# A change to a kernel

A Trainium2 kernel in Tile for eight cores. Each change is traced through the code before it is run; then its result is given, and at the end why.

## The inputs

From the reference program:

~~~python
kernel_name = 'mk_adaln_d1_jaxref_r4_683526'
~~~

The reference program's inputs, by name, type and shape, before any split over the cores:

~~~text
L0_attn_hidden_states: bfloat16 [8, 512, 256]
L0_attn_Wq: bfloat16 [256, 256]
L0_attn_Wk_down: bfloat16 [64, 256]
L0_attn_Wv_down: bfloat16 [64, 256]
L0_attn_q_to_latent: bfloat16 [16, 16, 64]
L0_attn_v_up: bfloat16 [16, 64, 16]
L0_attn_Wout: bfloat16 [256, 256]
L0_ffn_gate_w: bfloat16 [16, 256]
L0_ffn_up_w: bfloat16 [16, 1024, 256]
L0_ffn_up_b: bfloat16 [16, 1024]
L0_ffn_gw: bfloat16 [16, 1024, 256]
L0_ffn_gb: bfloat16 [16, 1024]
L0_ffn_down_w: bfloat16 [16, 256, 1024]
L0_ffn_down_b: bfloat16 [16, 256]
L0_ffn_sh_gate_w: bfloat16 [512, 256]
L0_ffn_sh_up_w: bfloat16 [512, 256]
L0_ffn_sh_down_w: bfloat16 [256, 512]
L0_c: bfloat16 [8, 256]
L0_wmod: bfloat16 [256, 1536]
~~~

## The kernel

This version passes the check below.

~~~python
from contextlib import ExitStack
import numpy as np
from concourse import mybir
import concourse.bass as bass
from concourse.libnrt import CoreAddress, get_dma_mask_from_physical, logical_to_physical_core_id
AF = mybir.ActivationFunctionType
ALU = mybir.AluOpType
AX = mybir.AxisListType
BF = mybir.dt.bfloat16
F16 = mybir.dt.float16
F32 = mybir.dt.float32
I32 = mybir.dt.int32
G8 = [list(range(8))]
NP = 4
LIMIT = 55.0
GRID = [-90.0, -17.0, -8.0, -4.0, -2.0, -1.0, 0.0, 0.25, 0.5, 0.75, 1.0, 1.25, 1.5, 2.0, 4.0, 8.0, 17.5]
def input_shard_spec():
    c = ("core_a", "core_b", "hbm")
    return {
        "L0_attn_hidden_states": (c, None, None),
        "L0_c": (c, None),
        "L0_ffn_up_w": (c, None, None),
        "L0_ffn_up_b": (c, None),
        "L0_ffn_gw": (c, None, None),
        "L0_ffn_gb": (c, None),
        "L0_ffn_down_w": (c, None, None),
        "L0_ffn_down_b": (c, None),
    }
def _pack(cols, dt):
    off, parts, o = {}, [], 0
    for n, a in cols.items():
        off[n] = (o, a.shape[1])
        o += a.shape[1]
        parts.append(a)
    return np.ascontiguousarray(np.concatenate(parts, 1)).astype(dt), off
def _consts():
    p = np.arange(128)
    c, e, k = p // 32, (p // 16) % 2, p % 16
    e2, b2 = p // 64, p % 64
    early = {
    }
    early["hms"] = 0.125 * ((p // 16)[:, None] == np.arange(8)[None])
    early["hm"] = ((p // 16)[:, None] == np.arange(32)[None]).astype(float)
    h = {}
    h["comb"] = ((e[:, None] == e[None]) & (k[:, None] == k[None])).astype(float)
    h["combh"] = -0.5 * h["comb"]
    h["esum"] = ((e[:, None] == e[None]) & (c[:, None] == 0)).astype(float)
    h["tri"] = ((e2[:, None] == e2[None]) & (b2[:, None] < b2[None])).astype(float)
    h["blk1"] = (e2[:, None] == e2[None]).astype(float)
    h["iota"] = np.tile(np.arange(512.0)[None], (128, 1))
    h["sid"] = np.repeat((p[:, None] + 128 * np.arange(4)[None]), 64, axis=1).astype(float)
    s4 = np.zeros((128, 32))
    for r in range(4):
        s4[r] = (np.arange(32) // 16) == (r % 2)
    h["sel4"] = s4
    h["blkb"] = (64.0 * b2)[:, None]
    f = {}
    f["pick"] = ((c[:, None] == 0) & (k[:, None] == 0) & (e[:, None] == e2[None])).astype(float)
    hh = np.arange(16)
    f["selq"] = (p[:, None] == 32 * (hh // 8) + hh % 8).astype(float)
    f["selk"] = (p[:, None] == 64 + 32 * (hh // 8) + hh % 8).astype(float)
    g = np.array(GRID)
    w = g[1:] - g[:-1]
    dlo = np.concatenate([[g[0]], g[1:16] - g[:15]])
    dst = np.concatenate([[w[0]], w[1:] - w[:-1]])
    f["tab"] = np.stack([dlo[k], dst[k]], 1)
    f["thr0"] = g[k][:, None]
    f["kv"] = (k / 16.0)[:, None]
    f["stepv"] = np.tile(np.array([1.0 / 16**n for n in range(1, NP)])[None], (128, 1))
    return _pack(early, np.float32), _pack(h, np.float16), _pack(f, np.float32)
def kernel(tc, ins, outs):
    nc = tc.nc
    V, S, P, T = nc.vector, nc.scalar, nc.gpsimd, nc.tensor
    I = {k.replace("L0_attn_", "").replace("L0_ffn_", "").replace("L0_", ""): v for k, v in ins.items()}
    out = outs[0]
    (etab, eoff), (htab, hoff), (ftab, foff) = _consts()
    edram = nc.inline_tensor(etab)
    hdr = nc.inline_tensor(htab)
    fdr = nc.inline_tensor(ftab)
    pid = nc.gpsimd.partition_id()
    with (
        tc.sbuf_pool(name="w", bufs=1) as W,
        tc.sbuf_pool(name="wk", bufs=2) as K2,
        tc.sbuf_pool(name="ex", bufs=5) as EX,
        tc.sbuf_pool(name="sl", bufs=1) as K1,
        tc.sbuf_pool(name="gx", bufs=8) as GX,
        tc.psum_pool(name="sm", bufs=2) as PA,
        tc.psum_pool(name="cx", bufs=2) as PC,
        tc.tile_pool(name="dr", bufs=1, space=bass.MemoryType.DRAM) as DR,
        ExitStack() as late,
    ):
        early = ExitStack()
        PB = early.enter_context(tc.psum_pool(name="big", bufs=2))
        def big(dt=F32):
            return PB.tile([128, 2, 512], F32, name="big")
        def tp():
            return PA.tile([128, 1024], BF, name="tp", tag="sm")
        def acc(shape, name="acc"):
            return PA.tile(shape, F32, name=name, tag="sm")
        npair = [0]
        def pair():
            npair[0] += 1
            if npair[0] % 3:
                return bank()[:], bank()[:]
            a0 = PC.tile([128, 512], F32, name="cxa", tag="cx")
            a1 = PC.tile([128, 512], F32, name="cxb", tag="cx")
            return a0[:], a1[:]
        cT = W.tile([128, 2], BF, name="cT")
        mhalf = W.tile([128, 4], F32, name="mhalf")
        V.memset(mhalf[:], -0.5)
        S.activation(W.tile([1, 1], F32, name="warm")[:], mhalf[0:1, 0:1], AF.Exp)
        x = W.tile([128, 4, 256], BF, name="x")
        wmA = W.tile([128, 2, 512], BF, name="wmA")
        wmB = W.tile([128, 2, 1024], BF, name="wmB")
        wqT = W.tile([128, 2, 256], BF, name="wqT")
        wkn = W.tile([64, 256], BF, name="wkn")
        wvn = W.tile([64, 256], BF, name="wvn")
        ql = W.tile([128, 2, 64], BF, name="ql")
        vu = W.tile([64, 16, 16], BF, name="vu")
        woT = W.tile([128, 2, 256], BF, name="woT")
        won = W.tile([128, 2, 256], BF, name="won")
        xT = W.tile([128, 2, 512], BF, name="xT")
        gwb = W.tile([128, 2, 16], BF, name="gwb")
        gw2n = W.tile([2, 256], BF, name="gw2n")
        biT = W.tile([128, 2, 16], BF, name="biT")
        ctE = W.tile([128, etab.shape[1]], F32, name="ctE")
        ctH = W.tile([128, htab.shape[1]], F16, name="ctH")
        ctF = W.tile([128, ftab.shape[1]], F32, name="ctF")
        hs = I["hidden_states"][0].rearrange("(a p) d -> p a d", p=128)
        wmd = I["wmod"].rearrange("(k p) j -> p k j", p=128)
        nc.sync.dma_start(out=x[:], in_=hs)
        with nc.allow_non_contiguous_dma(reason="256 elements"):
            nc.scalar.dma_start(out=cT[:], in_=I["c"].rearrange("o (k p) -> p (o k)", p=128))
        nc.scalar.dma_start(out=wmA[:], in_=wmd[:, :, 0:512])
        nc.sync.dma_start(out=ql[:], in_=I["q_to_latent"].rearrange("h d l -> (h d) l").rearrange("(k p) l -> p k l", p=128))
        nc.sync.dma_start(out=wkn[:], in_=I["Wk_down"][:, :])
        nc.sync.dma_start_transpose(wqT[:], I["Wq"][:, :])
        nc.gpsimd.dma_start(out=vu[:], in_=I["v_up"].rearrange("h l d -> l h d"))
        nc.sync.dma_start(out=ctE[:], in_=edram[:])
        nc.sync.dma_start(out=wvn[:], in_=I["Wv_down"][:, :])
        nc.sync.dma_start(out=wmB[:], in_=wmd[:, :, 512:1536])
        nc.sync.dma_start_transpose(woT[:], I["Wout"][:, :])
        nc.sync.dma_start_transpose(gwb[:], I["gate_w"][:, :])
        nc.sync.dma_start(out=won[:], in_=I["Wout"].rearrange("(k p) h -> p k h", p=128))
        nc.sync.dma_start_transpose(xT[:], I["hidden_states"][0])
        def cf(n):
            if n in eoff:
                o, wd = eoff[n]
                return ctE[:, o:o + wd]
            o, wd = foff[n]
            return ctF[:, o:o + wd]
        def ch(n):
            o, wd = hoff[n]
            return ctH[:, o:o + wd]
        upT = [W.tile([128, 2, 1024], BF, name=f"upT{e}") for e in range(2)]
        gnT = [W.tile([128, 2, 1024], BF, name=f"gnT{e}") for e in range(2)]
        dnT = [W.tile([128, 8, 256], BF, name=f"dnT{e}") for e in range(2)]
        sgT = W.tile([128, 2, 512], BF, name="sgT")
        suT = W.tile([128, 2, 512], BF, name="suT")
        sdT = W.tile([128, 4, 256], BF, name="sdT")
        nc.sync.dma_start(out=ctF[:], in_=fdr[:])
        nc.sync.dma_start(out=ctH[:], in_=hdr[:])
        nc.sync.dma_start_transpose(sgT[:], I["sh_gate_w"][:, :])
        nc.sync.dma_start_transpose(suT[:], I["sh_up_w"][:, :])
        nc.sync.dma_start_transpose(sdT[:], I["sh_down_w"][:, :])
        nc.sync.dma_start_transpose(biT[:, 0:1, :], I["up_b"].rearrange("e (f p) -> (e f) p", p=128))
        nc.sync.dma_start_transpose(biT[:, 1:2, :], I["gb"].rearrange("e (f p) -> (e f) p", p=128))
        for e in range(2):
            nc.sync.dma_start_transpose(gnT[e][:], I["gw"][e])
            nc.sync.dma_start_transpose(upT[e][:], I["up_w"][e])
            nc.sync.dma_start_transpose(dnT[e][:], I["down_w"][e])
        dbB = W.tile([128, 512], BF, name="dbB")
        nc.sync.dma_start(out=dbB[:], in_=I["down_b"].rearrange("(o e) d -> o (e d)", o=1).to_broadcast([128, 512]))
        dd = DR.tile([4096, 256], BF, name="dd")
        idb = W.tile([128, 128], BF, name="idb")
        idf = W.tile([128, 128], F32, name="idf")
        P.memset(idb[:], 0.0)
        P.affine_select(out=idb[:], in_=idb[:], pattern=[[-1, 128]], compare_op=ALU.not_equal, fill=1.0, base=0, channel_multiplier=1)
        P.tensor_copy(idf[:], idb[:])
        onef = W.tile([128, 128], F32, name="onef")
        P.memset(onef[:], 1.0)
        cf32 = W.tile([128, 2], F32, name="cf32")
        V.tensor_copy(cf32[:], cT[:])
        ce = W.tile([128, 2], F32, name="ce")
        S.activation(ce[:], cf32[:], AF.Exp, scale=-1.0)
        V.tensor_scalar(ce[:], ce[:], 1.0, None, op0=ALU.add)
        V.reciprocal(ce[:], ce[:])
        scf = W.tile([128, 2], F32, name="scf")
        V.tensor_tensor(scf[:], cf32[:], ce[:], op=ALU.mult)
        scT = W.tile([128, 2, 2], BF, name="scT")
        V.tensor_copy(scT[:, :, 0], scf[:])
        V.tensor_tensor(scT[:, :, 1], scf[:], scT[:, :, 0], op=ALU.subtract)
        mod = W.tile([128, 12], F32, name="mod")
        modp = W.tile([128, 12], F32, name="modp")
        def modcols(lo, n, src):
            pm = acc([128, 12, 2])
            for j in range(n):
                for k in range(2):
                    T.matmul(pm[:, j, :], lhsT=src[:, k, j * 128:(j + 1) * 128], rhs=scT[:, k, :], start=(k == 0), stop=(k == 1))
            V.reduce_sum(mod[:, lo:lo + n], pm[:, 0:n, :], axis=AX.X)
            V.tensor_scalar(modp[:, lo:lo + n], mod[:, lo:lo + n], 1.0, None, op0=ALU.add)
        modcols(0, 4, wmA)
        def guard4(dst, src, half):
            V.tensor_scalar(half, src, 0.0, 0.5, op0=ALU.is_ge, op1=ALU.subtract)
            V.tensor_tensor(dst, src, half, op=ALU.mult)
            V.scalar_tensor_tensor(dst, dst, 0.125, half, op0=ALU.max, op1=ALU.mult)
        gaG = W.tile([128, 256], F32, name="gaG")
        sbB = W.tile([128, 256], F32, name="sbB")
        cbB = W.tile([128, 256], F32, name="cbB")
        gbG = W.tile([128, 256], F32, name="gbG")
        gb4 = W.tile([128, 256], F32, name="gb4")
        gbs = W.tile([128, 256], F32, name="gbs")
        scB = W.tile([128, 2, 2, 128], BF, name="scB")
        def row(lo, dst):
            pb_ = acc([128, 256])
            for i in range(4):
                T.matmul(pb_[:], lhsT=scB[:, i // 2, i % 2, :], rhs=wmB[:, i // 2, lo:lo + 256], start=(i == 0), stop=(i == 3))
            if dst is cbB:
                S.activation(dst[:], pb_[:], AF.Copy, bias=1.0)
            elif dst is sbB:
                S.copy(dst[:], pb_[:])
            else:
                gbt = K2.tile([128, 256], F32, name="gbt")
                guard4(dst[:], pb_[:], gbt[:])
        def late_gb():
            if True:
                gbt = K2.tile([128, 256], F32, name="gbt")
                P.tensor_scalar(gbt[:], gbs[:], 0.0, 0.5, op0=ALU.is_ge, op1=ALU.subtract)
                P.tensor_tensor(gbs[:], gbs[:], gbt[:], op=ALU.mult)
                P.tensor_scalar(gbs[:], gbs[:], 0.125, None, op0=ALU.max)
                P.tensor_tensor(gbG[:], gbs[:], gbt[:], op=ALU.mult)
        def late_cols():
            modcols(4, 6, wmB[:, :, 0:768])
            V.tensor_copy(scB[:], scT[:].unsqueeze(3).to_broadcast([128, 2, 2, 128]))
        def late_ga():
            row(0, gaG)
            V.scalar_tensor_tensor(wog[:], woT[:], 4.0, gaG[:].unsqueeze(1).to_broadcast([128, 2, 256]), op0=ALU.mult, op1=ALU.mult)
        def late_b():
            row(256, sbB)
            row(512, cbB)
        def late_sdg():
            P.tensor_scalar(gb4[:], gbG[:], 4.0, None, op0=ALU.mult)
            for f in range(4):
                P.tensor_tensor(sdg[:, f, :], sdT[:, f, :], gb4[:], op=ALU.mult)
        def transposed(dst, blocks, eng=None):
            t_ = tp()
            o = 0
            for b in blocks:
                rows, w_ = b.shape[0], b.shape[1]
                T.transpose(t_[0:w_, o:o + rows], b, idb[0:rows, 0:rows])
                o += rows
            n = blocks[0].shape[1]
            src = t_[0:n, 0:o]
            if eng is S:
                S.copy(dst, src)
            else:
                V.tensor_copy(dst, src)
        qlT = W.tile([64, 256], BF, name="qlT")
        wkf = W.tile([128, 2, 256], BF, name="wkf")
        wvf = W.tile([128, 2, 256], BF, name="wvf")
        transposed(qlT[:], [ql[:, k, :] for k in range(2)], S)
        for wn, rhs, dst in ((wkn, qlT[:], wkf), (wvn, vu[:].rearrange("p h d -> p (h d)"), wvf)):
            pf = big()[:, 0, :].rearrange("p (k n) -> p k n", k=2)
            for k in range(2):
                T.matmul(pf[:, k, :], lhsT=wn[:, k * 128:(k + 1) * 128], rhs=rhs, start=True, stop=True)
            S.copy(dst[:], pf)
        def ln_stats(src, n, mv, rs):
            for a in range(n):
                st = K2.tile([128, 6], F32, name="st")
                V.bn_stats(st[:], src(a))
                V.bn_aggr(mv[:, a, :], st[:])
            V.tensor_scalar(rs, mv[:, 0:n, 1], 1e-5, None, op0=ALU.add)
            P.tensor_tensor(rs, rs, mhalf[:, 0:n], op=ALU.pow)
        mv1 = W.tile([128, 4, 2], F32, name="mv1")
        rs1 = W.tile([128, 4], F32, name="rs1")
        ln_stats(lambda a: x[:, a, :], 4, mv1, rs1[:])
        xn = W.tile([128, 4, 256], BF, name="xn")
        for a in range(4):
            V.tensor_scalar(xn[:, a, :], x[:, a, :], mv1[:, a, 0:1], rs1[:, a:a + 1], op0=ALU.subtract, op1=ALU.mult)
        hT = W.tile([128, 2, 512], BF, name="hT")
        tph = tp()
        for k in range(2):
            for a in range(4):
                T.transpose(tph[:, k * 512 + a * 128:k * 512 + (a + 1) * 128], xn[:, a, k * 128:(k + 1) * 128], idb[:])
        V.tensor_scalar(hT[:, 0, :], tph[:, 0:512], modp[:, 2:3], mod[:, 0:1], op0=ALU.mult, op1=ALU.add)
        S.activation(hT[:, 1, :], tph[:, 512:1024], AF.Identity, scale=modp[:, 3:4], bias=mod[:, 1:2])
        QT = W.tile([128, 2, 512], BF, name="QT")
        KT = W.tile([128, 2, 512], BF, name="KT")
        def proj(wt, oc, ps_):
            for k in range(2):
                T.matmul(ps_[:], lhsT=wt[:, k, oc * 128:(oc + 1) * 128], rhs=hT[:, k, :], start=(k == 0), stop=(k == 1))
            return ps_[:]
        def cxt():
            return PC.tile([128, 512], F32, name="cxp", tag="cx")
        S.copy(QT[:, 0, :], proj(wqT, 0, cxt()))
        S.copy(KT[:, 0, :], proj(wkf, 0, cxt()))
        Qm = W.tile([128, 2, 8, 512], BF, name="Qm", tag="qa")
        lastmask, lastmm = [], []
        def mask_q(oc, h):
            lastmask[:] = [V.tensor_scalar(Qm[:, oc, h, :], QT[:, oc, :], cf("hms")[:, h:h + 1], None, op0=ALU.mult).ins]
        mask_q(0, 0)
        mask_q(0, 1)
        mask_q(0, 2)
        mask_q(0, 3)
        Va = W.tile([128, 4, 16, 17], BF, name="Va")
        vam = P.memset(Va[:, :, :, 16:17], 1.0)
        with tc.issue_after(vam.ins):
            zt = W.tile([128, 512], BF, name="zt")
            P.memset(zt[:], 0.0)
            for i in range(4):
                nc.sync.dma_start(out=dd[i * 1024:(i + 1) * 1024, :].rearrange("(p b a) d -> p b (a d)", p=128, b=4), in_=zt[:].unsqueeze(1).to_broadcast([128, 4, 512]))
            nc.gpsimd.dma_start(out=gw2n[:], in_=I["gate_w"][bass.ds(pid * 2, 2), :])
        wog = W.tile([128, 2, 256], BF, name="wog")
        sdg = W.tile([128, 4, 256], BF, name="sdg")
        gw2T = W.tile([128, 2, 2], BF, name="gw2T")
        bif = W.tile([128, 2, 16], F32, name="bif")
        gwm = W.tile([128, 2, 16], F32, name="gwm")
        gws = W.tile([128, 2, 16], F32, name="gws")
        GH = W.tile([128, 2, 16], F32, name="GH")
        gwc = W.tile([128, 2, 16], F32, name="gwc")
        gwx = W.tile([128, 2, 2, 16], BF, name="gwx")
        gac = W.tile([128, 2], F32, name="gac")
        gah = W.tile([128, 2], F32, name="gah")
        gg = W.tile([128, 2, 16], F32, name="gg")
        ggx = W.tile([128, 2, 2, 16], BF, name="ggx")
        w2x = W.tile([128, 2, 2, 16], BF, name="w2x")
        def late_small():
            for k in range(2):
                V.tensor_scalar(gwm[:, k, :], gwb[:, k, :], modp[:, 8 + k:9 + k], None, op0=ALU.mult)
                V.tensor_scalar(gws[:, k, :], gwb[:, k, :], mod[:, 6 + k:7 + k], None, op0=ALU.mult)
            yield
            pgh = acc([128, 2, 16])
            for i, g_ in enumerate((gwm, gws)):
                for k in range(2):
                    T.matmul(pgh[:, i, :], lhsT=onef[:], rhs=g_[:, k, :], start=(k == 0), stop=(k == 1))
            V.tensor_copy(GH[:], pgh[:])
            V.scalar_tensor_tensor(gwc[:], GH[:, 0, :].unsqueeze(1).to_broadcast([128, 2, 16]), -1.0 / 256, gwm[:], op0=ALU.mult, op1=ALU.add)
            V.tensor_copy(gwx[:, 0], gwc[:])
            V.tensor_tensor(gwx[:, 1], gwc[:], gwx[:, 0], op=ALU.subtract)
        def late_w2():
            guard4(gac[:], mod[:, 4:6], gah[:])
            for k in range(2):
                V.tensor_scalar(gg[:, k, :], gwc[:, k, :], gac[:, k:k + 1], 4.0, op0=ALU.mult, op1=ALU.mult)
            V.tensor_copy(ggx[:, 0], gg[:])
            V.tensor_tensor(ggx[:, 1], gg[:], ggx[:, 0], op=ALU.subtract)
            yield
            pw = acc([128, 2, 16])
            for oc in range(2):
                for i in range(4):
                    T.matmul(pw[:, oc, :], lhsT=won[:, i // 2, oc * 128:(oc + 1) * 128], rhs=ggx[:, i % 2, i // 2, :], start=(i == 0), stop=(i == 3))
            V.tensor_copy(w2x[:, 0], pw[:])
            V.tensor_tensor(w2x[:, 1], pw[:], w2x[:, 0], op=ALU.subtract)
        def late_bias():
            V.tensor_copy(bif[:], biT[:])
            transposed(gw2T[:].rearrange("p a b -> p (a b)"), [gw2n[:, k * 128:(k + 1) * 128] for k in range(2)])
        flag = W.tile([1, 1], I32, name="flag")
        E_ = mybir.EngineType
        slow = []
        def logit_bound():
            hm = W.tile([128, 32], BF, name="hm")
            V.tensor_copy(hm[:], cf("hm"))
            sq = W.tile([128, 4, 512], BF, name="sq", tag="act")
            for i in range(4):
                src = (QT, KT)[i // 2][:, i % 2, :]
                V.tensor_tensor(sq[:, i, :], src, src, op=ALU.mult)
            yield
            pn = acc([128, 512])
            for i in range(4):
                T.matmul(pn[32 * i:32 * i + 32, :], lhsT=hm[:], rhs=sq[:, i, :], start=True, stop=True, tile_position=(0, 32 * i))
            nrm = W.tile([128, 1], F32, name="nrm")
            V.reduce_max(nrm[:], pn[:], axis=AX.X)
            yield
            pnn = acc([16, 2])
            T.matmul(pnn[:, 0:1], lhsT=cf("selq"), rhs=nrm[:], start=True, stop=True)
            T.matmul(pnn[:, 1:2], lhsT=cf("selk"), rhs=nrm[:], start=True, stop=True)
            nq = W.tile([16, 2], F32, name="nq")
            V.tensor_copy(nq[:], pnn[:])
            over = W.tile([16, 1], F32, name="over")
            V.tensor_tensor(over[:], nq[:, 0:1], nq[:, 1:2], op=ALU.mult)
            V.tensor_scalar(over[:], over[:], 64.0 * LIMIT * LIMIT, None, op0=ALU.is_gt)
            yield
            pf_ = acc([1, 1])
            T.matmul(pf_[:], lhsT=onef[0:16, 0:1], rhs=over[:], start=True, stop=True)
            with nc.allow_low_precision(reason="a count of at most 16"):
                V.reduce_sum(flag[:], pf_[:], axis=AX.X)
        def behind(fn):
            def go():
                with tc.issue_after(lastmm[0]), tc.issue_after(lastmask[0]):
                    fn()
            return go
        def v_proj():
            for i in range(4):
                if i % 2 == 0:
                    pv = cxt()
                for k in range(2):
                    T.matmul(pv[:, (i % 2) * 256:(i % 2 + 1) * 256], lhsT=hT[:, k, i * 128:(i + 1) * 128], rhs=wvf[:, k, :], start=(k == 0), stop=(k == 1))
                if i % 2:
                    V.tensor_copy(Va[:, i - 1:i + 1, :, 0:16], pv[:].rearrange("p (i h d) -> p i h d", i=2, h=16))
            for h in range(4, 8):
                mask_q(0, h)
        def second_half():
            V.tensor_copy(QT[:, 1, :], proj(wqT, 1, acc([128, 512])))
            S.copy(KT[:, 1, :], proj(wkf, 1, acc([128, 512])))
            for h in range(8):
                mask_q(1, h)
        lb, sm, w2 = logit_bound(), late_small(), late_w2()
        def step(gen):
            return behind(lambda: next(gen, None))
        fill = [behind(v_proj), behind(second_half), behind(late_cols), behind(late_ga), step(sm), behind(late_b), step(sm), step(w2),
                None, step(w2), step(lb), None, step(lb), step(lb), step(lb)]
        x2 = W.tile([128, 4, 256], F32, name="x2")
        h2T = W.tile([128, 2, 512], BF, name="h2T")
        h2n = W.tile([128, 4, 256], BF, name="h2n")
        zz = W.tile([16, 2, 512], BF, name="zz")
        mv2 = W.tile([128, 4, 2], F32, name="mv2")
        rs2 = W.tile([128, 4], F32, name="rs2")
        def modulated(j):
            tm = K2.tile([128, 256], F32, name="tm")
            V.scalar_tensor_tensor(tm[:], x2[:, j, :], mv2[:, j, 0:1], cbB[:], op0=ALU.subtract, op1=ALU.mult)
            V.scalar_tensor_tensor(h2n[:, j, :], tm[:], rs2[:, j:j + 1], sbB[:], op0=ALU.mult, op1=ALU.add)
        cls_pool, lastexp = [], []
        NOSYNC = mybir.DependencyInfo(mybir.DependencyClass.NoSync, mybir.DependencyReason.DATA)
        units = []
        for j in (3, 0, 1, 2):
            nh = min(8 // (j + 1), 8)
            us = [(oc, h0, nh) for oc in range(2) for h0 in range(0, 8, nh)]
            units += [(j, u, n == len(us) - 1) for n, u in enumerate(us)]
        def logits(j, u):
            oc, h0, nh = u
            pb = big()[:].rearrange("p b n -> p (b n)")
            for i in range(j + 1):
                step = min(nh, 4)
                for h in range(0, nh, step):
                    o = (i * nh + h) * 128
                    lastmm[:] = [T.matmul(pb[:, o:o + step * 128], lhsT=KT[:, oc, i * 128:(i + 1) * 128],
                             rhs=Qm[:, oc, h0 + h:h0 + h + step, j * 128:(j + 1) * 128], start=True, stop=True).ins]
            wd = nh * (j + 1) * 128
            eT = EX.tile([128, 1024], BF, name="eT", tag="eT")
            lastexp[:] = [S.activation(eT[:, 0:wd], pb[:, 0:wd], AF.Exp).ins]
            dg = eT[:, j * nh * 128:wd].rearrange("p (h t) -> p h t", h=nh)
            af = P.affine_select(out=dg, in_=dg, pattern=[[0, nh], [1, 128]], compare_op=ALU.is_ge,
                                 fill=0.0, base=0, channel_multiplier=-1)
            cls_pool[:] = [af.ins]
            return eT
        def ctx(bank):
            return bank[:, 0:272].rearrange("p (h d) -> p h d", h=16)
        def context(j, u, eT, pc):
            oc, h0, nh = u
            for hh in range(nh):
                h = 8 * oc + h0 + hh
                for i in range(j + 1):
                    o = (i * nh + hh) * 128
                    T.matmul(pc[:, h, :], lhsT=eT[:, o:o + 128], rhs=Va[:, i, h, :], start=(i == 0), stop=(i == j))
        def post_stages(j, bank):
            pc = ctx(bank)
            ts = slice(j * 128, (j + 1) * 128)
            rec = K2.tile([128, 16], F32, name="rec")
            V.reciprocal(rec[:], pc[:, :, 16])
            hd = K2.tile([128, 16, 16], BF, name="hd")
            V.tensor_tensor(hd[:], pc[:, :, 0:16], rec[:].unsqueeze(2).to_broadcast([128, 16, 16]), op=ALU.mult)
            yield
            hdT = K2.tile([128, 2, 128], BF, name="hdT")
            hv = hd[:].rearrange("p h d -> p (h d)")
            transposed(hdT[:].rearrange("p a b -> p (a b)"), [hv[:, oc * 128:(oc + 1) * 128] for oc in range(2)])
            yield
            pa = big()[:, 0, :] if j == 2 else acc([128, 512], "pa")
            pb_ = big()[:, 0, :] if j == 2 else pa
            po, pz, pzt = pa[:, 0:256], pb_[:, 256:272], pb_[0:16, 272:400]
            for oc in range(2):
                T.matmul(po, lhsT=hdT[:, oc, :], rhs=wog[:, oc, :], start=(oc == 0), stop=(oc == 1))
            for i in range(4):
                T.matmul(pz, lhsT=xT[:, i // 2, ts], rhs=gwx[:, i % 2, i // 2, :], start=(i == 0), stop=False)
            for i in range(4):
                T.matmul(pz, lhsT=hdT[:, i // 2, :], rhs=w2x[:, i % 2, i // 2, :], start=False, stop=(i == 3))
            V.tensor_tensor(x2[:, j, :], po, x[:, j, :], op=ALU.add)
            ln_stats(lambda a: x2[:, j, :], 1, mv2[:, j:j + 1], rs2[:, j:j + 1])
            zt_ = K2.tile([128, 16], F32, name="ztok")
            V.scalar_tensor_tensor(zt_[:], pz, rs2[:, j:j + 1], GH[:, 1, :], op0=ALU.mult, op1=ALU.add)
            V.tensor_scalar(zt_[:], zt_[:], 17.0, -90.0, op0=ALU.min, op1=ALU.max)
            yield
            T.transpose(pzt, zt_[:], idf[:])
            V.tensor_copy(zz[:, 0, ts], pzt)
            V.tensor_tensor(zz[:, 1, ts], pzt, zz[:, 0, ts], op=ALU.subtract)
        def post(j, bank):
            for _ in post_stages(j, bank):
                pass
        AHEAD = 3
        pend, pcs, donej, active = [], {}, [], []
        def drain_one():
            j, u, last, eT = pend.pop(0)
            if j not in pcs:
                pcs[j] = PC.tile([128, 512], F32, name="pcx", tag="cx")
            context(j, u, eT, ctx(pcs[j]))
            if last:
                donej.append(j)
        for n, (j, u, last) in enumerate(units):
            if n == 16:
                with tc.high_priority():
                    slow.append(nc.values_load(flag[0:1, 0:1], engines=(E_.Pool, E_.Activation, E_.PE, E_.DVE), min_val=0, max_val=16))
            eT = logits(j, u)
            pend.append((j, u, last, eT))
            if len(pend) > AHEAD:
                drain_one()
            if fill:
                f_ = fill.pop(0)
                if f_:
                    f_()
            for g_ in list(active):
                with tc.issue_after(lastmm[0]):
                    if next(g_, 0) == 0:
                        active.remove(g_)
            if donej:
                jj = donej.pop(0)
                active.append(post_stages(jj, pcs[jj]))
                next(active[-1])
        for g_ in active:
            for _ in g_:
                pass
        while pend:
            drain_one()
        while fill:
            fill.pop(0)()
        while donej:
            jj = donej.pop(0)
            post(jj, pcs[jj])
        act = W.tile([128, 4, 512], BF, name="act_s", tag="act")
        with tc.issue_after(lastexp[0]):
            pgb = big()[:, 0, 0:256]
            for i in range(4):
                T.matmul(pgb, lhsT=scB[:, i // 2, i % 2, :], rhs=wmB[:, i // 2, 768:1024], start=(i == 0), stop=(i == 3))
            S.copy(gbs[:], pgb)
        def shared_f(hf, f, eng, banks=None):
            cs = slice(hf * 256, hf * 256 + 256)
            pg_, pu_ = banks or pair()
            for k in range(2):
                T.matmul(pg_[:, 0:256], lhsT=sgT[:, k, f * 128:(f + 1) * 128], rhs=h2T[:, k, cs], start=(k == 0), stop=(k == 1))
            for k in range(2):
                T.matmul(pu_[:, 0:256], lhsT=suT[:, k, f * 128:(f + 1) * 128], rhs=h2T[:, k, cs], start=(k == 0), stop=(k == 1))
            sg = K2.tile([128, 256], BF, name="sgs")
            S.activation(sg[:], pg_[:, 0:256], AF.Silu)
            if eng is P:
                us = K2.tile([128, 256], BF, name="us")
                S.copy(us[:], pu_[:, 0:256])
                P.tensor_tensor(act[:, f, cs], us[:], sg[:], op=ALU.mult)
            else:
                V.tensor_tensor(act[:, f, cs], pu_[:, 0:256], sg[:], op=ALU.mult)
        def slow_attention():
            for j in range(4):
                pc = PC.tile([128, 512], F32, name="pcx", tag="cx")
                n = (j + 1) * 128
                nh = min(8 // (j + 1), 8)
                nb = nh // 2
                for oc in range(2):
                    for h0 in range(0, 8, nh):
                        pb = big()
                        for hh in range(nh):
                            T.matmul(pb[:, hh // nb, (hh % nb) * n:(hh % nb + 1) * n], lhsT=Qm[:, oc, h0 + hh, j * 128:n], rhs=KT[:, oc, 0:n], start=True, stop=True)
                        ls = K1.tile([128, 2, 512], F32, name="ls")
                        S.activation(ls[:, :, 0:nb * n], pb[:, :, 0:nb * n], AF.Copy, scale=-1.0)
                        lv = ls[:, :, 0:nb * n].rearrange("p b (h k) -> p b h k", h=nb)
                        dv = lv[:, :, :, j * 128:n]
                        P.affine_select(out=dv, in_=dv, pattern=[[0, 2], [0, nb], [-1, 128]], compare_op=ALU.is_ge, fill=1e30, base=0, channel_multiplier=1)
                        nm = K2.tile([128, 8], F32, name="nm")
                        V.tensor_reduce(nm[:, 0:nh].rearrange("p (b h) -> p b h", b=2), lv, axis=AX.X, op=ALU.min)
                        en = K1.tile([128, 2, 512], BF, name="en")
                        for hh in range(nh):
                            hs_ = slice((hh % nb) * n, (hh % nb + 1) * n)
                            S.activation(en[:, hh // nb, hs_], ls[:, hh // nb, hs_], AF.Exp, scale=-1.0, bias=nm[:, hh:hh + 1])
                        t_ = tp()
                        for hh in range(nh):
                            for i in range(j + 1):
                                o = (hh * (j + 1) + i) * 128
                                c0 = (hh % nb) * n + i * 128
                                T.transpose(t_[:, o:o + 128], en[:, hh // nb, c0:c0 + 128], idb[:])
                        et = K1.tile([128, 1024], BF, name="et")
                        V.tensor_copy(et[:, 0:nh * n], t_[:, 0:nh * n])
                        for hh in range(nh):
                            h = 8 * oc + h0 + hh
                            for i in range(j + 1):
                                o = (hh * (j + 1) + i) * 128
                                T.matmul(ctx(pc)[:, h, :], lhsT=et[:, o:o + 128], rhs=Va[:, i, h, :], start=(i == 0), stop=(i == j))
                post(j, pc)
        with tc.If(slow[0] > 0):
            slow_attention()
        early.close()
        PS = late.enter_context(tc.psum_pool(name="bank", bufs=4))
        def bank():
            return PS.tile([128, 512], F32, name="bank")
        for j in range(4):
            modulated(j)
        warm2 = S.activation(W.tile([1, 1], F32, name="warm2")[:], h2n[0:1, 0, 0:1], AF.Silu)
        zr = W.tile([4, 8, 512], BF, name="zr")
        zb = [W.tile([128, 64], BF, name=f"zb{v}") for v in range(2)]
        hdram = DR.tile([4096, 256], BF, name="hdram")
        with tc.issue_after(cls_pool[-1]):
            P.memset(zr[:, 0, 0:1], 0.0)
        with tc.collective(replica_groups=G8, shared_outs=[zr[:], zb[0][:], zb[1][:], hdram[:]], sems=4) as cc:
            s0, s1, s3, s2 = cc.sems
            i0 = cc.remote_dma_broadcast_einops(zr[:], zz[:], remote_sem=s0, rearrange="R (S e) v t -> S (v e) R t")
            i1 = cc.remote_dma_broadcast_einops(zb[0][:], zz[:, 0, :], remote_sem=s1, rearrange="R (S e) (i j) -> S (e R i) j", sizes={"i": 8})
            i3 = cc.remote_dma_broadcast_einops(zb[1][:], zz[:, 1, :], remote_sem=s3, rearrange="R (S e) (i j) -> S (e R i) j", sizes={"i": 8})
            i2 = cc.remote_dma_broadcast_einops(hdram[:].rearrange("(r a p) d -> r a p d", r=8, a=4), h2n[:], remote_sem=s2, repeat="R p a d -> S R a p d")
            with tc.issue_after(cc.triggers[-1].ins):
                late_gb()
                late_sdg()
            cc.wait_inc(s0, i0, acquire=[zr[:]])
            cc.wait_inc(s1, i1, acquire=[zb[0][:]])
            cc.wait_inc(s3, i3, acquire=[zb[1][:]])
            cc.wait_inc(s2, i2, acquire=[hdram[:]])
        sel4 = W.tile([4, 32], BF, name="sel4")
        with tc.issue_after(cls_pool[-1]):
            P.tensor_copy(sel4[:], ch("sel4")[0:4, :])
        ps = [bank() for _ in range(2)]
        for hf in range(2):
            for c in range(4):
                psi = T.matmul(ps[hf][32 * c:32 * c + 32, :], lhsT=sel4[:], rhs=zr[:, 2 * c + hf, :], start=True, stop=True, tile_position=(0, 32 * c))
        thr = W.tile([128, NP + 1], F32, name="thr")
        lo = W.tile([128, NP + 1], F32, name="lo")
        stp = W.tile([128, NP + 1], F32, name="stp")
        base = W.tile([128, NP + 1], F32, name="base")
        tcur = cf("thr0")
        j1 = W.tile([128, 512], BF, name="j1")
        j2 = W.tile([128, 512], BF, name="j2")
        fbs = (bank(), bank())
        tsh = PC.tile([128, 2, 512], BF, name="tsh", tag="cx")
        cxs = [PC.tile([128, 512], F32, name="cxs", tag="cx") for _ in range(2)]
        for n in range(NP):
            cnt = K2.tile([128, 2], F16, name="cnt")
            V.tensor_scalar(j1[:], ps[0][:], tcur, None, op0=ALU.is_ge, op1=ALU.add, accum_out=cnt[:, 0:1])
            with nc.allow_low_precision(reason="sums of 512 signs are exact in fp16"):
                sgi = S.activation(j2[:], ps[1][:], AF.Sign, bias=tcur, scale=-1.0, accum_out=cnt[:, 1:2])
            if n == 0:
                tc.add_manual_dep(sgi.ins, warm2.ins.name, NOSYNC, reason="the function table is loaded first")
                with tc.issue_after(psi.ins), tc.issue_after(sgi.ins):
                    for j in range(4):
                        for k in range(2):
                            T.transpose(tsh[:, k, j * 128:(j + 1) * 128], h2n[:, j, k * 128:(k + 1) * 128], idb[:])
                    for hf in range(2):
                        S.copy(h2T[:, :, hf * 256:hf * 256 + 256], tsh[:, :, hf * 256:hf * 256 + 256])
            pt = acc([128, 2])
            T.matmul(pt[:, 0:1], lhsT=ch("comb"), rhs=cnt[:, 0:1], start=True, stop=False)
            T.matmul(pt[:, 0:1], lhsT=ch("combh"), rhs=cnt[:, 1:2], start=False, stop=True)
            wv = K2.tile([128, 2], F16, name="wv")
            pj = acc([128, 2])
            if n == 0:
                V.scalar_tensor_tensor(wv[:], pt[:, 0:1].to_broadcast([128, 2]), -512.0, cf("tab"), op0=ALU.is_ge, op1=ALU.mult)
                esm = T.matmul(pj[:], lhsT=ch("esum"), rhs=wv[:], start=True, stop=True)
                V.tensor_copy(lo[:, 0:1], pj[:, 0:1])
                V.tensor_copy(stp[:, 0:1], pj[:, 1:2])
                V.scalar_tensor_tensor(thr[:, 1:2], stp[:, 0:1], cf("kv"), lo[:, 0:1], op0=ALU.mult, op1=ALU.add)
                V.tensor_scalar(stp[:, 1:NP], cf("stepv"), stp[:, 0:1], None, op0=ALU.mult)
                V.tensor_tensor(base[:, 0:1], lo[:, 0:1], stp[:, 1:2], op=ALU.subtract)
                V.scalar_tensor_tensor(base[:, 1:2], stp[:, 1:2], cf("kv"), base[:, 0:1], op0=ALU.mult, op1=ALU.add)
            else:
                wvi = V.tensor_scalar(wv[:, 0:1], pt[:, 0:1], -512.0, None, op0=ALU.is_ge)
                esm = T.matmul(pj[:, 0:1], lhsT=ch("esum"), rhs=wv[:, 0:1], start=True, stop=True)
                if n < NP - 1:
                    V.scalar_tensor_tensor(thr[:, n + 1:n + 2], pj[:, 0:1], stp[:, n:n + 1], base[:, 1:2], op0=ALU.mult, op1=ALU.add)
                V.scalar_tensor_tensor(lo[:, n:n + 1], pj[:, 0:1], stp[:, n:n + 1], base[:, 0:1], op0=ALU.mult, op1=ALU.add)
                if n < NP - 1:
                    V.tensor_tensor(base[:, 0:1], lo[:, n:n + 1], stp[:, n + 1:n + 2], op=ALU.subtract)
                    V.scalar_tensor_tensor(base[:, 1:2], stp[:, n + 1:n + 2], cf("kv"), base[:, 0:1], op0=ALU.mult, op1=ALU.add)
            tcur = thr[:, n + 1:n + 2]
            with tc.issue_after(esm.ins), tc.issue_after(sgi.ins):
                shared_f(0, n, P, (fbs, cxs)[n % 2])
        ed = W.tile([128, 2], F32, name="ed")
        V.tensor_copy(ed[:, 0:1], lo[:, NP - 1:NP])
        V.tensor_tensor(ed[:, 1:2], lo[:, NP - 1:NP], stp[:, NP - 1:NP], op=ALU.add)
        pe = acc([128, 2])
        T.matmul(pe[:], lhsT=cf("pick"), rhs=ed[:], start=True, stop=True)
        tlh = W.tile([128, 2], F32, name="tlh")
        tlhc = V.tensor_copy(tlh[:], pe[:])
        zs = W.tile([128, 64], F32, name="zs")
        V.tensor_tensor(zs[:], zb[0][:], zb[1][:], op=ALU.add)
        m1 = W.tile([128, 64], BF, name="m1")
        m2 = W.tile([128, 64], BF, name="m2")
        tot = W.tile([128, 2], F16, name="tot")
        V.tensor_scalar(m1[:], zs[:], tlh[:, 1:2], None, op0=ALU.is_ge, op1=ALU.add, accum_out=tot[:, 0:1])
        V.tensor_scalar(m2[:], zs[:], tlh[:, 0:1], None, op0=ALU.is_ge, op1=ALU.add, accum_out=tot[:, 1:2])
        pof = acc([128, 4])
        T.matmul(pof[:, 0:2], lhsT=ch("tri"), rhs=tot[:], start=True, stop=True)
        pofi = T.matmul(pof[:, 2:4], lhsT=ch("blk1"), rhs=tot[:], start=True, stop=True)
        with tc.issue_after(pofi.ins):
            shared_f(1, 0, P, fbs)
            shared_f(1, 1, P, cxs)
        of = W.tile([128, 4], F32, name="of")
        V.tensor_copy(of[:], pof[:])
        need = W.tile([128, 1], F32, name="need")
        V.tensor_scalar(need[:], of[:, 2:3], -1.0, 512.0, op0=ALU.mult, op1=ALU.add)
        c1 = W.tile([128, 64], F32, name="c1")
        c2 = W.tile([128, 64], F32, name="c2")
        zero64 = W.tile([128, 64], BF, name="zero64")
        V.memset(zero64[:], 0.0)
        V.tensor_tensor_scan(c1[:], m1[:], zero64[:], of[:, 0:1], op0=ALU.add, op1=ALU.add)
        V.tensor_tensor_scan(c2[:], m2[:], zero64[:], of[:, 1:2], op0=ALU.add, op1=ALU.add)
        V.tensor_tensor(c2[:], c2[:], c1[:], op=ALU.subtract)
        pay = W.tile([128, 2, 66], F16, name="pay")
        with tc.issue_after(tlhc.ins):
            V.memset(pay[:], 0.0)
            V.tensor_copy(pay[:, 0, 64:65], ch("blkb"))
            V.tensor_scalar(pay[:, 1, 64:65], ch("blkb"), -1.0, None, op0=ALU.mult)
        V.scalar_tensor_tensor(pay[:, 0, 0:64], c2[:], need[:], c1[:], op0=ALU.min, op1=ALU.add)
        cex = W.tile([128, 2], F32, name="cex")
        V.tensor_tensor(cex[:, 0:1], of[:, 1:2], of[:, 0:1], op=ALU.subtract)
        V.scalar_tensor_tensor(cex[:, 0:1], cex[:, 0:1], need[:], of[:, 0:1], op0=ALU.min, op1=ALU.add)
        V.tensor_copy(cex[:, 1:2], pay[:, 0, 63:64])
        V.tensor_scalar(pay[:, 1, 0:64], pay[:, 0, 0:64], -1.0, None, op0=ALU.mult)
        oh = W.tile([128, 2, 512], F16, name="oh")
        for i in range(2):
            V.tensor_scalar(oh[:, i, :], ch("iota"), cex[:, i:i + 1], None, op0=ALU.is_ge)
        idx = [W.tile([128, 4], I32, name=f"idx{e}") for e in range(2)]
        for e in range(2):
            pg = acc([128, 4, 66])
            for q in range(4):
                for i in range(2):
                    pgi = T.matmul(pg[:, q, :], lhsT=oh[64 * e:64 * e + 64, i, q * 128:(q + 1) * 128], rhs=pay[64 * e:64 * e + 64, i, :], start=(i == 0), stop=(i == 1))
            le = K2.tile([128, 4, 64], BF, name="le")
            V.tensor_tensor(le[:], pg[:, :, 0:64], ch("sid").rearrange("p (q j) -> p q j", q=4), op=ALU.is_le)
            ct = K2.tile([128, 4], F32, name="ct")
            V.reduce_sum(ct[:], le[:], axis=AX.X)
            idi = V.tensor_tensor(idx[e][:], ct[:], pg[:, :, 64], op=ALU.add)
        IOA = bass.IndirectOffsetOnAxis
        U32 = mybir.dt.uint32
        xgs = []
        gathers = []
        for e in range(2):
            for q in range(4):
                xg = GX.tile([128, 256], BF, name="xg")
                gi = P.indirect_dma_start(out=xg[:], out_offset=None, in_=hdram[:], in_offset=IOA(ap=idx[e][:, q:q + 1].bitcast(U32), axis=0))
                xgs.append(xg)
                gathers.append(gi.ins)
        bs = W.tile([128, 4, 256], F32, name="bs")
        with tc.issue_after(pgi.ins), tc.issue_after(sgi.ins), tc.issue_after(idi.ins):
            late_bias()
            for f in range(2, 4):
                shared_f(1, f, V)
            for a in range(4):
                pd = acc([128, 256])
                for f in range(4):
                    T.matmul(pd[:], lhsT=act[:, f, a * 128:(a + 1) * 128], rhs=sdg[:, f, :], start=(f == 0), stop=(f == 3))
                V.tensor_tensor(bs[:, a, :], pd[:], x2[:, a, :], op=ALU.add)
        xgT = [W.tile([128, 2, 512], BF, name=f"xgT{e}") for e in range(2)]
        sc = [W.tile([128, 4], F32, name=f"sc{e}") for e in range(2)]
        acb = W.tile([128, 2, 8, 512], BF, name="acb", tag="qa")
        ac = [acb[:, e] for e in range(2)]
        dsc = [EX.tile([128, 4, 256], BF, name=f"dsc{e}", tag="eT") for e in range(2)]
        def gather_T(e, q):
            xg = xgs[4 * e + q]
            t_ = tp()
            for k in range(2):
                T.transpose(t_[:, k * 128:(k + 1) * 128], xg[:, k * 128:(k + 1) * 128], idb[:])
            V.tensor_copy(xgT[e][:, :, q * 128:(q + 1) * 128], t_[:, 0:256].rearrange("p (k t) -> p k t", k=2))
        def gather_score(e):
            psc = acc([128, 4])
            for q in range(4):
                for k in range(2):
                    T.matmul(psc[:, q:q + 1], lhsT=xgT[e][:, k, q * 128:(q + 1) * 128], rhs=gw2T[:, k, e:e + 1], start=(k == 0), stop=(k == 1))
            S.activation(sc[e][:], psc[:], AF.Tanh, scale=0.5)
            V.tensor_scalar(sc[e][:], sc[e][:], 0.5, 0.5, op0=ALU.mult, op1=ALU.add)
        def scaled_bias(e, q):
            S.activation(dsc[e][:, q, :], dbB[:, e * 256:(e + 1) * 256], AF.Copy, scale=sc[e][:, q:q + 1])
        def gate_up_mm(e, f, pg_, pu_, cs):
            for w_, p_ in ((gnT, pg_), (upT, pu_)):
                for k in range(2):
                    T.matmul(p_[:, cs], lhsT=w_[e][:, k, f * 128:(f + 1) * 128], rhs=xgT[e][:, k, cs], start=(k == 0), stop=(k == 1))
        def gate_up(e, f, begun=None):
            if True:
                pg_, pu_ = begun or pair()
                if not begun:
                    gate_up_mm(e, f, pg_, pu_, slice(0, 512))
                sg = K2.tile([128, 512], BF, name="sg")
                S.activation(sg[:], pg_, AF.Silu, bias=bif[:, 1, e * 8 + f:e * 8 + f + 1])
                V.scalar_tensor_tensor(ac[e][:, f, :], pu_, bif[:, 0, e * 8 + f:e * 8 + f + 1], sg[:], op0=ALU.add, op1=ALU.mult)
        done0 = [[], []]
        def down(e, q):
            sc_prev = done0[e]
            if True:
                pd = acc([128, 256])
                for f in range(8):
                    T.matmul(pd[:], lhsT=ac[e][:, f, q * 128:(q + 1) * 128], rhs=dnT[e][:, f, :], start=(f == 0), stop=(f == 7))
                eo = EX.tile([128, 256], BF, name="eo")
                V.scalar_tensor_tensor(eo[:], pd[:], sc[e][:, q:q + 1], dsc[e][:, q, :], op0=ALU.mult, op1=ALU.add)
                sct = P.indirect_dma_start(out=dd[:], out_offset=IOA(ap=idx[e][:, q:q + 1].bitcast(U32), axis=0), in_=eo[:], in_offset=None,
                                           compute_op=ALU.add, oob_is_err=True)
                for p_ in sc_prev:
                    tc.declare_no_dep(sct.ins, p_, reason="distinct rows")
                for p_ in done0[0] if e else ():
                    tc.add_manual_dep(sct.ins, p_.name, mybir.DependencyInfo(mybir.DependencyClass.Sync, mybir.DependencyReason.DATA), reason="adds to the same rows")
                sc_prev.append(sct.ins)
        first = {}
        for q in range(4):
            gather_T(0, q)
            for f in range(3):
                if q == 0:
                    first[f] = pair()
                gate_up_mm(0, f, *first[f], slice(q * 128, q * 128 + 128))
        for f in range(8):
            gate_up(0, f, first.get(f))
            if f == 1:
                gather_score(0)
            if f >= 2 and f < 6:
                gather_T(1, f - 2)
            if f >= 4:
                scaled_bias(0, f - 4)
        for f in range(8):
            gate_up(1, f)
            if f < 4:
                down(0, f)
            if f == 4:
                gather_score(1)
            if f >= 4:
                scaled_bias(1, f - 4)
        for q in range(4):
            down(1, q)
        ddv = dd[:].rearrange("(s a p) d -> s a p d", s=8, a=4)
        rc = [W.tile([128, 8, 256], BF, name=f"rc{a}") for a in range(4)]
        fin = [W.tile([128, 8, 256], BF, name=f"fin{a}") for a in range(4)]
        y = W.tile([128, 4, 256], BF, name="y")
        with tc.issue_after(gathers[-1]):
            for a in range(4):
                P.memset(fin[a][:], 0.0)
        with tc.collective(replica_groups=G8, shared_outs=[r[:] for r in rc + fin], sems=8) as cc:
            inc = [cc.remote_dma_broadcast_einops(rc[a][:], ddv[:, a], remote_sem=cc.sems[a], rearrange="R S p d -> S p R d") for a in range(4)]
            for trig in cc.triggers:
                for p_ in done0[1]:
                    tc.add_manual_dep(trig.ins, p_.name, mybir.DependencyInfo(mybir.DependencyClass.Sync, mybir.DependencyReason.DATA), reason="sends the summed rows")
            for a in range(4):
                cc.wait_inc(cc.sems[a], inc[a], acquire=[rc[a][:]])
            for a in range(4):
                pr = acc([128, 256])
                for r in range(8):
                    T.matmul(pr[:], lhsT=idb[:], rhs=rc[a][:, r, :], start=(r == 0), stop=(r == 7))
                tmp = K2.tile([128, 256], F32, name="tmp")
                V.scalar_tensor_tensor(tmp[:], pr[:], 4.0, gbG[:], op0=ALU.mult, op1=ALU.mult)
                V.tensor_tensor(y[:, a, :], tmp[:], bs[:, a, :], op=ALU.add)
            for a in range(4):
                for arm in tc.SwitchCoreId([mybir.EngineType.Pool]):
                    rank = arm.logical % 8
                    first_ = arm.logical - rank
                    dst = logical_to_physical_core_id(first_, arm.node_id_4)
                    to = CoreAddress.from_physical(dst)
                    mask = get_dma_mask_from_physical(int(arm) % 128, dst)
                    cc.remote_dma(fin[a][:, rank, :], y[:, a, :], remote_sem=cc.sems[4 + a], pid=to.pnc, routing_id=to.rid, dma_engine_mask=mask)
                    if rank == 0:
                        total = sum(get_dma_mask_from_physical(logical_to_physical_core_id(first_ + r, arm.node_id_4), dst).bit_count() for r in range(8))
                        cc.wait_inc(cc.sems[4 + a], total, acquire=[fin[a][:]])
        with tc.If(nc.sync.partition_id() == 0):
            for a in range(4):
                nc.sync.dma_start(out=out[:, a * 128:(a + 1) * 128, :].rearrange("b p d -> p b d"), in_=fin[a][:])
~~~

## The check

Each version is built for the chip and then run in the instruction-level simulator with its race detector on. The run must end, and the outputs must be finite and agree with the reference within bounds. A version can fail by a data race, a semaphore race, a deadlock, NaN or inf, wrong values, a read of memory that it has not written, or a refusal by the build. The simulator fills memory that was never written with NaN and refuses most reads of bytes that still belong to an earlier tile. Tile gives a tile its slot at its first write; tiles of one tag take their slots in the order in which the code first writes them, while other ready work may be reordered; a deadlock over slots is found when the kernel is built.

## Change 1, to the kernel above

~~~diff
--- before.py
+++ after.py
@@ -296,12 +296,10 @@
         S.copy(KT[:, 0, :], proj(wkf, 0, cxt()))
         Qm = W.tile([128, 2, 8, 512], BF, name="Qm", tag="qa")
         lastmask, lastmm = [], []
-        def mask_q(oc, h):
-            lastmask[:] = [V.tensor_scalar(Qm[:, oc, h, :], QT[:, oc, :], cf("hms")[:, h:h + 1], None, op0=ALU.mult).ins]
-        mask_q(0, 0)
-        mask_q(0, 1)
-        mask_q(0, 2)
-        mask_q(0, 3)
+        def mask_q(oc, lo, hi):
+            for h in range(8):
+                lastmask[:] = [V.tensor_scalar(Qm[:, oc, h, lo:hi], QT[:, oc, lo:hi], cf("hms")[:, h:h + 1], None, op0=ALU.mult).ins]
+        mask_q(0, 384, 512)
         Va = W.tile([128, 4, 16, 17], BF, name="Va")
         vam = P.memset(Va[:, :, :, 16:17], 1.0)
         with tc.issue_after(vam.ins):
@@ -396,17 +394,16 @@
                     T.matmul(pv[:, (i % 2) * 256:(i % 2 + 1) * 256], lhsT=hT[:, k, i * 128:(i + 1) * 128], rhs=wvf[:, k, :], start=(k == 0), stop=(k == 1))
                 if i % 2:
                     V.tensor_copy(Va[:, i - 1:i + 1, :, 0:16], pv[:].rearrange("p (i h d) -> p i h d", i=2, h=16))
-            for h in range(4, 8):
-                mask_q(0, h)
         def second_half():
             V.tensor_copy(QT[:, 1, :], proj(wqT, 1, acc([128, 512])))
             S.copy(KT[:, 1, :], proj(wkf, 1, acc([128, 512])))
-            for h in range(8):
-                mask_q(1, h)
+            mask_q(1, 384, 512)
         lb, sm, w2 = logit_bound(), late_small(), late_w2()
         def step(gen):
             return behind(lambda: next(gen, None))
-        fill = [behind(v_proj), behind(second_half), behind(late_cols), behind(late_ga), step(sm), behind(late_b), step(sm), step(w2),
+        def rest(oc):
+            return behind(lambda: mask_q(oc, 0, 384))
+        fill = [behind(v_proj), behind(second_half), behind(late_cols), rest(0), behind(late_ga), step(sm), rest(1), behind(late_b), step(sm), step(w2),
                 None, step(w2), step(lb), None, step(lb), step(lb), step(lb)]
         x2 = W.tile([128, 4, 256], F32, name="x2")
         h2T = W.tile([128, 2, 512], BF, name="h2T")
@@ -494,7 +491,7 @@
             if last:
                 donej.append(j)
         for n, (j, u, last) in enumerate(units):
-            if n == 16:
+            if n == 18:
                 with tc.high_priority():
                     slow.append(nc.values_load(flag[0:1, 0:1], engines=(E_.Pool, E_.Activation, E_.PE, E_.DVE), min_val=0, max_val=16))
             eT = logits(j, u)
@@ -759,10 +756,11 @@
             V.tensor_scalar(sc[e][:], sc[e][:], 0.5, 0.5, op0=ALU.mult, op1=ALU.add)
         def scaled_bias(e, q):
             S.activation(dsc[e][:, q, :], dbB[:, e * 256:(e + 1) * 256], AF.Copy, scale=sc[e][:, q:q + 1])
+        gum = []
         def gate_up_mm(e, f, pg_, pu_, cs):
             for w_, p_ in ((gnT, pg_), (upT, pu_)):
                 for k in range(2):
-                    T.matmul(p_[:, cs], lhsT=w_[e][:, k, f * 128:(f + 1) * 128], rhs=xgT[e][:, k, cs], start=(k == 0), stop=(k == 1))
+                    gum[:] = [T.matmul(p_[:, cs], lhsT=w_[e][:, k, f * 128:(f + 1) * 128], rhs=xgT[e][:, k, cs], start=(k == 0), stop=(k == 1)).ins]
         def gate_up(e, f, begun=None):
             if True:
                 pg_, pu_ = begun or pair()
@@ -789,7 +787,8 @@
                 sc_prev.append(sct.ins)
         first = {}
         for q in range(4):
-            gather_T(0, q)
+            with tc.issue_after(gum[0]) if q else ExitStack():
+                gather_T(0, q)
             for f in range(3):
                 if q == 0:
                     first[f] = pair()
~~~

### Trace

1. Hunks in order.
   - `mask_q(oc, h)` becomes `mask_q(oc, lo, hi)`. It loops over 8 heads and writes `Qm[:, oc, h, lo:hi]` from `QT[:, oc, lo:hi]` and `hms`. The first call covers columns 384:512 of oc 0.
   - `v_proj` loses the masks for heads 4 to 7, and `second_half` masks only columns 384:512 of oc 1.
   - `rest(oc)` masks columns 0:384. Two entries go into `fill`, so later entries shift by one or two trips ("sm" PSUM tag, `wog`, `gwx`, `w2x`, `sq`, `flag`).
   - The load of `flag` moves from trip 16 to trip 18.
   - `gum` holds the last matmul of `gate_up_mm`.
   - `gather_T(0, q)` for q = 1 to 3 is traced under `tc.issue_after(gum[0])` ("sm" tag, `xgT[0]`).

2. The units. `nh = min(8 // (j + 1), 8)` gives 2, 8, 4, 2 for j = 3, 0, 1, 2. So trips 0–7 are j=3 (oc 0 on 0–3, oc 1 on 4–7), trip 8 is j=0 oc 0, trip 9 is j=0 oc 1, 10–13 are j=1, and 14–21 are j=2. There are 22 trips.

3. The new `fill` by trip: 0 v_proj, 1 second_half, 2 late_cols, 3 rest(0), 4 late_ga, 5 sm, 6 rest(1), 7 late_b, 8 sm, 9 w2, 10 None, 11 w2, 12 lb, 13 None, 14 lb, 15 lb, 16 lb. That is 17 entries, one per trip.

4. Is any byte of `Qm` read before it is written? `logits` reads `Qm[:, oc, h0 + h:h0 + h + step, j * 128:(j + 1) * 128]`.
   - Trip 0 reads oc 0, heads 0–1, columns 384:512, written by `mask_q(0, 384, 512)`, which covers all 8 heads. Trip 3 reads heads 6–7 of the same range.
   - Trip 4 reads oc 1, columns 384:512, written in trip 1 by `second_half` after its `QT[:, 1, :]` copy.
   - Trip 8 reads oc 0, columns 0:128, all heads, written in trip 3. Trip 9 reads oc 1, written in trip 6.
   - j=1 and j=2 read 128:256 and 256:384, inside `0, 384`.

   The pieces 0:384 and 384:512 make up 512 for each oc, so `slow_attention` also finds every column written. Every write is traced before its read, so Tile holds a RAW edge for each. Closed.

5. Are the new mask operands legal and right? `V.tensor_scalar` reads bf16 `QT` in SBUF and a `[128, 1]` fp32 pointer scalar, and writes bf16 in SBUF, all from partition 0. It has one tensor input, so the two-input quadrant hang of the Trainium skill's VectorE page does not apply. `hms` is the same 8 columns for either oc. Starts at column 384 or 0 of bf16 are element aligned. The values equal the old ones.

6. Does the closure take the right oc? `rest(oc)` binds `oc` as a parameter before the lambda is made, so `rest(0)` and `rest(1)` differ. The names `lo, hi` are local to `mask_q`, and the later tile `lo` belongs to the outer scope.

7. Can `issue_after(lastmask[0])` close a cycle? `go` evaluates `lastmask[0]` on entry, so a rest block follows the mask traced before it: for `rest(0)` the last mask of `second_half`, for `rest(1)` the last of `rest(0)`. Later fill work on VectorE queues behind `rest(1)`. The masks need only `QT` and `ctE`. Every edge points backward in the trace.

8. Are shifted fill results ready for `post_stages`? Unit 7 is drained at trip 10 (four pending against `AHEAD` 3), so j=3 has stage 1 at trip 10, stage 2 at 11, stage 3 at 12, stage 4 at 13. Stage 3 reads `wog` (late_ga, trip 4), `gwx` and `GH` (second sm, trip 8) and `w2x` (second w2, trip 11). Within a trip, fill runs before the active stages, and 11 precedes 12 anyway. The margin is one trip, but it holds.

9. Are the fill steps still in dependency order? `late_cols` (2) writes `scB` and `modp` 4–9 before `late_ga` (4), sm (5) and `late_b` (7). `gwc` (8) comes before the first w2 (9), `gg`/`ggx` (9) before the second (11). `sbB` and `cbB` are read only after the loop. Closed.

10. Can the "sm" tag, with two slots, deadlock under the new interleave? First writes from trip 11 on: `pw` (11), j=3 `tp` (11), j=3 `pa` (12), j=0 `tp` (13), `pn` (14), j=0 `pa` (14), `pnn` (15), `pf_` (16), j=1 `tp` (17), j=1 `pa` (18). Only `pa` lives across a yield, until stage 4.
    - j=3 `pa` lives from 12 to 13; in trip 13 stage 4 comes first in `active`, then the j=0 `tp` takes the other slot. `pn` at 14 needs a slot already free.
    - j=0 `pa` lives from 14 to 15. `pnn` at 15, traced before stage 4, takes the slot of `pn`, whose reader `reduce_max` was in trip 14. `pf_` at 16 follows stage 4.
    - j=1 `pa` lives from 18 to 19 with no fill left.

    No first write waits on a reader traced after it. Closed.

11. Do "cx" and "big" change? The `pcx` first writes fall in trips 3, 11, 13 and 17 as set by the drain, which is untouched. `v_proj` keeps its two `cxt` tiles in trip 0. `rest` allocates nothing. Closed.

12. Is `flag` written before the load? `logit_bound` has three yields, so the fourth `next` writes it: trip 16. The load is at trip 18 < 22, so `slow` is filled before `tc.If(slow[0] > 0)`. Had 16 stayed, the load would come first in trip 16, ahead of the write; 18 avoids that. `high_priority` raises urgency but the RAW edge on `flag` remains.

    Could the PE load block the matmul that feeds it? `pf_` is traced two trips earlier, and the load becomes ready only after `reduce_sum` has written `flag`.

13. `sq` (trip 12) reads complete `QT` and `KT`; `act` of the same tag is first written after the loop. The order is kept.

14. Is `gum` defined when read? `with tc.issue_after(gum[0]) if q else ExitStack():` evaluates `gum[0]` only for q ≥ 1. After q = 0, three `gate_up_mm` calls have set it. `ExitStack` is imported. The `.ins` of a matmul is the kind of object `lastmm` already passes to `issue_after`.

15. Does the new edge deadlock? For q = 1 the PE transposes go behind the `upT`, k = 1 matmul of `first[2]` at q = 0. That matmul needs `xgT[0][:, :, 0:128]` (from q = 0's transposes) and its bank slots.
    - Pair numbers: `shared_f(1, 2)` and `(1, 3)` take 1 and 2 (four "bank" slots), `first[0]` takes 3 ("cx"), `first[1]` and `first[2]` take 4 and 5 ("bank").
    - The slots of 4 and 5 free when the Silu and multiply of `shared_f(1, 2..3)` have read them. Those need `h2T` and weights, not a later `gather_T`.
    - "cx" for 3 frees after `shared_f(1, 1, P, cxs)`.

    Middle trip q = 2 and last q = 3 repeat the pattern with pairs already held. The VectorE copy in `gather_T` gets no edge, as it is not on TensorE. Closed.

16. Do the partial sums survive? Each `gate_up_mm` issues k=0 with `start` then k=1 on one bank and one column slice. The next slice's `first_mm` clears bits but not data, by the Trainium skill's PSUM page, and the earlier slice is complete by then. The edge only delays transposes into other banks.

17. Weighing. The riskiest new access is the trip 8 and 9 read of columns 0:128, covered by `rest(0)` in trip 3 and `rest(1)` in trip 6. The next is stage 3's `w2x` read in trip 12, covered by the second w2 step in trip 11. The moved `flag` load clears its write by two trips. No new slot cycle, stale read or illegal operand turned up. The forecast is that the version passes.

Verdict before the run: it passes the check (chance of passing: 92 in 100).

### Result

The version passed the check.

## Why change 1 passed

A near version read memory that it had not written, or went out of bounds:

~~~text
concourse.bass_interp.WorkerFailure: Worker process crashed during simulation: 1 (exit code 1), 2 (exit code 1), 3 (exit code 1), 4 (exit code 1), 5 (exit code 1), 6 (exit code 1), 7 (exit code 1), 8 (exit code 1)
Worker 1 raised RuntimeError: Attempt to read data for sbuf tensor flag_316 (id: 82) accessed memory that's uninitialized
(The other workers' errors are in this exception's `raised`, and on stderr.)
~~~

From that version to this one:

~~~diff
--- before.py
+++ after.py
@@ -492,5 +492,5 @@
                 donej.append(j)
         for n, (j, u, last) in enumerate(units):
-            if n == 16:
+            if n == 18:
                 with tc.high_priority():
                     slow.append(nc.values_load(flag[0:1, 0:1], engines=(E_.Pool, E_.Activation, E_.PE, E_.DVE), min_val=0, max_val=16))
~~~

The easiest place to break was the read of `flag`. The change inserts `rest(0)` and `rest(1)` into `fill`, which grows from 15 entries to 17. One entry is popped per trip, so the last `step(lb)`, whose `V.reduce_sum(flag[:], pf_[:], axis=AX.X)` is the only write of `flag`, moves from trip 14 to trip 16.

In a trip the test on `n` and its `nc.values_load(flag[0:1, 0:1], ...)` are traced before `fill.pop(0)`. With `if n == 16:` the load is therefore traced ahead of the write, and no earlier write exists for a dependency to attach to. The near version differs only in that line, and its message names `flag_316` as uninitialized. `if n == 18:` traces the load two trips after the write, so Tile orders it behind the reduction. In the kernel before the change the same `16` was safe because the write fell in trip 14.

The deciding rule comes from the code, as the message bears out: a read depends only on writes traced before it. `Qm` columns 0:384 pass the same test. They are written in trips 3 and 6 and first read in trips 8 and 9.

The trace in hindsight. The forecast was right. Step 12 decided it: it put the write of `flag` in trip 16 and said that with 16 kept "the load would come first in trip 16, ahead of the write", which is the near version's fault. Recounted: 22 units, 17 fill entries, `pcx` first writes in trips 3, 11, 13 and 17, `w2x` written in trip 11 and read in trip 12. The run settles, for this build and simulator, the doubts of steps 10 and 15 about slot cycles in the "sm" tag and behind `gum[0]`. A chip was not run. No step rested on left-out lines.

To carry over. When entries are inserted into a list of work popped once per loop trip, recount the trip of each later entry and compare it with every fixed trip number that reads its result, including which comes first within a trip.
